# A change to a kernel

A Trainium2 kernel in raw Bass. Each change is traced through the code before it is run; then its result is given, and at the end why.

## The inputs

From the reference program:

~~~python
kernel_name = 'mk_early_fusion_d4_tok_img256_r4_21d20f'
~~~

The reference program's inputs, by name, type and shape:

~~~text
x: float32 [64, 64, 64, 3]
txt: float32 [64, 32, 64]
L0_tok_input_grid: float32 [64, 64, 2]
L0_tok_P_w: float32 [5, 32]
L0_tok_P_b: float32 [32]
L0_tok_spec_wr: float32 [4, 32, 32, 16, 16]
L0_tok_spec_wi: float32 [4, 32, 32, 16, 16]
L0_tok_conv_w: float32 [4, 32, 32, 3, 3]
L0_tok_conv_b: float32 [4, 32]
L0_tok_Q1_w: float32 [32, 32]
L0_tok_Q1_b: float32 [32]
L0_tok_Q2_w: float32 [32, 1]
L0_tok_Q2_b: float32 [1]
L0_attn_Wq: float32 [64, 512]
L0_attn_bq: float32 [512]
L0_attn_Wk: float32 [64, 512]
L0_attn_bk: float32 [512]
L0_attn_Wv: float32 [64, 512]
L0_attn_bv: float32 [512]
L0_attn_Wu: float32 [512, 64]
L0_attn_bu: float32 [64]
L0_ffn_gate_w: float32 [64, 16]
L0_ffn_gate_b: float32 [16]
L0_ffn_w1: float32 [16, 64, 128]
L0_ffn_b1: float32 [16, 128]
L0_ffn_w2: float32 [16, 128, 64]
L0_ffn_b2: float32 [16, 64]
L0_ffn_gamma: float32 [64]
L0_ffn_beta: float32 [64]
L1_attn_W_qk: float32 [2, 64, 64]
L1_attn_b_qk: float32 [2, 64]
L1_attn_W_v: float32 [64, 64]
L1_attn_b_v: float32 [64]
L1_attn_gamma: float32 [64]
L1_attn_beta: float32 [64]
L1_ffn_gate_w: float32 [64, 8]
L1_ffn_gate_b: float32 [8]
L1_ffn_w1: float32 [8, 64, 256]
L1_ffn_b1: float32 [8, 256]
L1_ffn_w2: float32 [8, 256, 64]
L1_ffn_b2: float32 [8, 64]
L2_attn_e: float32 [4, 512, 64]
L2_attn_p: float32 [512, 64]
L2_attn_ln_scale: float32 [64]
L2_attn_W_q: float32 [8, 64, 64]
L2_attn_W_k: float32 [8, 64, 64]
L2_attn_W_v: float32 [8, 64, 64]
L2_attn_W_o: float32 [64, 512]
L2_attn_gamma: float32 [1, 8, 1, 1]
L2_ffn_sW1: float32 [64, 64]
L2_ffn_sb1: float32 [64]
L2_ffn_sW2: float32 [64, 128]
L2_ffn_sb2: float32 [128]
L2_ffn_sW3: float32 [128, 64]
L2_ffn_sb3: float32 [64]
L2_ffn_eW1: float32 [4, 64, 128]
L2_ffn_eb1: float32 [4, 128]
L2_ffn_eW2: float32 [4, 128, 64]
L2_ffn_eb2: float32 [4, 64]
L2_ffn_eW3: float32 [4, 64, 64]
L2_ffn_eb3: float32 [4, 64]
L2_ffn_gW: float32 [64, 4]
L2_ffn_gb: float32 [4]
L3_attn_Wq: float32 [64, 64]
L3_attn_Wk: float32 [64, 64]
L3_attn_Wv: float32 [64, 64]
L3_attn_w_mlp: float32 [32]
L3_attn_b_mlp: float32 [1]
L3_ffn_Wq_pk: float32 [64, 512]
L3_ffn_pk_keys: float32 [2, 64, 8, 32]
L3_ffn_Wq: float32 [64, 512]
L3_ffn_keys_table: float32 [32768, 64]
L3_ffn_values_table: float32 [32768, 64]
L3_ffn_Wo: float32 [512, 64]
~~~

## The kernel

This version passes the check below. Parts that the changes do not touch are left out, as marked.

~~~python
import itertools
from contextlib import ExitStack
import concourse.bass as bass
from concourse import mybir
F32 = mybir.dt.float32
BF16 = mybir.dt.bfloat16
ALU = mybir.AluOpType
ACT = mybir.ActivationFunctionType
AX = mybir.AxisListType
T, S, E, G = 96, 64, 64, 4
NG = S // G
TG = T * G
EPS = 1e-5
# ... lines 14 to 19 left out
    def sem(self, name):
        self.sems.append(self.enter_context(self.nc.semaphore(name)))
        return self.sems[-1]
# ... lines 23 to 39 left out
    def __init__(self, eng, sem, n, per, first=0):
        self.eng, self.sem, self.n, self.per, self.k, self.first = eng, sem, n, per, 0, first
# ... lines 42 to 49 left out
    def done(self):
        assert self.k == self.per, f"{self.k} links, not {self.per}"
def group_of(H, g):
    return H[:, bass.ds(G * g, G), :]
def over(x, n):
    return x.unsqueeze(2).to_broadcast([x.shape[0], x.shape[1], n])
class Norm:
    LINKS = 6
    def __init__(self, ctx, nc, tag):
        self.st = ctx.enter_context(nc.sbuf_tensor(f"{tag}_st", [T, 5, G], F32))
        self.xc = ctx.enter_context(nc.sbuf_tensor(f"{tag}_xc", [T, G, E], F32))
        self.xn = ctx.enter_context(nc.sbuf_tensor(f"{tag}_xn", [T, G, 128], F32))
        self.xt = ctx.enter_context(nc.sbuf_tensor(f"{tag}_xt", [E + 1, TG], F32))
        self.var_ready = ctx.sem(f"{tag}_var_ready")
        self.std_ready = ctx.sem(f"{tag}_std_ready")
        self.xn_ready = ctx.sem(f"{tag}_xn_ready")
        self.turned = ctx.sem(f"{tag}_turned")
        self.xt_ready = ctx.sem(f"{tag}_xt_ready")
    def pads(self, dve, link):
        link(dve.memset(self.xn[:], 0.0))
        link(dve.memset(self.xn[:, :, E:E + 1], 1.0))
    def moments(self, dve, link, x, ready):
        st, xc, sq = self.st, self.xc, self.xn[:, :, 0:E]
# ... lines 73 to 79 left out
        st, xc, sq = self.st, self.xc, self.xn[:, :, 0:E]
# ... lines 81 to 92 left out
    def vector(self, dve, link, x, n, scale=None):
# ... lines 94 to 104 left out
    def tensor(self, pe, n, bank, ident):
        pe.wait_ge(self.xn_ready, n + 1)
        for s in range(G):
            mm = pe.transpose(bank[:, T * s:T * s + T], self.xn[:, s, :], ident[0:T, 0:T])
        mm.then_inc(self.turned, 1)
# ... lines 110 to 112 left out
    def deviation(self, act, n):
        act.wait_ge(self.var_ready, n + 1)
        act.activation(self.st[:, 3], self.st[:, 2], ACT.Sqrt).then_inc(self.std_ready, 1)
    def copy_turned(self, act, n, bank):
        act.wait_ge(self.turned, n + 1)
        act.activation(self.xt[:], bank[0:E + 1, 0:TG], ACT.Copy).then_inc(self.xt_ready, 1)
def build_tokenizer(nc, d, H, gp_sems):
    NG, NB, PIX, LAYERS = 16, 8, 4096, 4
# ... lines 121 to 124 left out
        def sb(name, shape):
            return ctx.enter_context(nc.sbuf_tensor(f"ft_{name}", shape, F32))
        def ps(name):
            return ctx.enter_context(nc.psum_tensor(f"ft_{name}", [128, 512], F32))
        def sem(name):
            return ctx.sem(f"ft_{name}")
# ... lines 131 to 137 left out
        ident = sb("ident", [128, 128])
# ... lines 139 to 143 left out
        consts = [(ident, "ident"), (dft_w, "dft_w"), (dft_h, "dft_h"), (conv_0, "conv_0"), (lift_t, "lift_t"),
                  (conv_w, "conv_w"), (conv_b, "conv_b"), (q1_w, "q1_w"), (q1_b, "q1_b"), (q2_w, "q2_w"), (q2_b, "q2_b"),
                  (inv_h, "inv_h"), (inv_w, "inv_w")]
# ... lines 147 to 149 left out
        xt = sb("xt", [128, 2, 512])
# ... lines 151 to 164 left out
        consts_in, txt_in, border_out, pad_zero = sem("consts_in"), sem("txt_in"), sem("border_out"), sem("pad_zero")
# ... lines 166 to 179 left out
        xt_done, xt_ready, line_done, line_ready = sem("xt_done"), sem("xt_ready"), sem("line_done"), sem("line_ready")
# ... lines 181 to 634 left out
            def keep_turned(m):
                dve.wait_ge(ot_done, m + 1)
                if m >= 1:
                    dve.wait_ge(z_done, 2 * m)
                dve.tensor_copy(flat(ot[:]), pb[1][:]).then_inc(ot_ready, 1)
# ... lines 640 to 719 left out
        def sb(name, shape, dtype=F32):
            return ctx.enter_context(nc.sbuf_tensor(f"{tag}_{name}", shape, dtype))
        def sem(name):
            return ctx.sem(f"{tag}_{name}")
# ... lines 724 to 726 left out
        ident = sb("ident", [128, 128])
        wqk, wv, wo = sb("wqk", [128, 8, 128]), sb("wv", [128, 512]), sb("wo", [128, 4, E])
        consts = [(ident, "ident"), (wqk, f"{tag}_wqk"), (wv, f"{tag}_wv"), (wo, f"{tag}_wo")]
# ... lines 730 to 732 left out
            q2, k2 = sb("sq", [128, 2, 4, 2, 2 * T]), sb("sk", [128, 2, 4, 2, 2 * T])
# ... lines 734 to 739 left out
        st, xc, sq = sb("st", [T, 4, PER_CHUNK]), sb("xc", [T, PER_CHUNK, E]), sb("xsq", [T, PER_CHUNK, E])
        xn = sb("xn", [T, 2, PER_CHUNK, E])
        xt = sb("xt", [128, 2, 2, T])
# ... lines 743 to 746 left out
        consts_in, cast, bias_done, bias_ready = sem("consts_in"), sem("cast"), sem("bias_done"), sem("bias_ready")
        chain_dve, chain_att = sem("chain_dve"), sem("chain_att")
        var_ready, std_ready, xn_ready, h_based = sem("var_ready"), sem("std_ready"), sem("xn_ready"), sem("h_based")
        turned, xt_ready = sem("turned"), sem("xt_ready")
# ... lines 751 to 753 left out
        o_done, o_ready, y_done, h_ready = sem("o_done"), sem("o_ready"), sem("y_done"), sem("h_ready")
# ... lines 755 to 826 left out
            def turn(i):
                for b in range(2):
                    take(f"t{b}", pt_ready, i + 1)
                pe.wait_ge(p_ready, i + 1)
                for h in range(HEADS):
                    j = h // 2
                    mm = pe.transpose(PT[0:T, h % 2, T * j:T * j + T], p[:, i % R, h % 2, T * j:T * j + T], ident[0:T, 0:T])
                mm.then_inc(pt_done, 1)
# ... lines 835 to 874 left out
            def deviation(c):
                act.wait_ge(var_ready, c + 1)
                act.activation(st[:, 3], st[:, 2], ACT.Sqrt).then_inc(std_ready, 1)
# ... lines 878 to 964 left out
            def front(m, item, bank):
                if item in (9, 10):
                    j = item - 9
                    dve.wait_ge(v_done, 2 * m + j + 1)
                    dve.tensor_copy(v[:, m % 2, 2 * j:2 * j + 2, :], bank[0:T]).then_inc(v_ready, 1)
# ... lines 970 to 984 left out
            def keep_turned(i):
                dve.wait_ge(pt_done, i + 1)
                dve.tensor_copy(pt[:, i % 2], PT[0:T, :, 0:384]).then_inc(pt_ready, 1)
            def add(i):
                dve.wait_ge(y_done, i + 1)
                if not gauss and i % PER_CHUNK == 0:
                    dve.wait_ge(h_based, i // PER_CHUNK + 1)
                dve.tensor_tensor(H[:, i, :], H[:, i, :], Z[0:T, 1, 0:E], ALU.add).then_inc(h_ready, 1)
# ... lines 993 to 1021 left out
    PAD, MARK = -1e30, -3e38
    def __init__(self, ctx, nc, tag, experts):
        def sb(name, shape):
            return ctx.enter_context(nc.sbuf_tensor(f"{tag}_{name}", shape, F32))
        def sem(name):
            return ctx.sem(f"{tag}_{name}")
        self.x, self.w = experts, experts + 8
        self.val = sb("val", [T, G, self.w])
        self.mark = sb("mark", [T, G, self.w])
        self.top8 = sb("top8", [T, G, 8])
        self.find = sb("find", [T, G, 8])
        self.ex = sb("ex", [T, G, experts])
        self.small = sb("small", [T, 2, G])
        self.spare = sb("spare", [T, 3])
        self.comb = sb("comb", [T, G, 128])
        self.combt = sb("combt", [128, TG])
        self.exp_in, self.exp_out = sem("exp_in"), sem("exp_out")
        self.logits_done = sem("logits_done")
        self.comb_ready, self.comb_turned, self.combt_ready = sem("comb_ready"), sem("comb_turned"), sem("combt_ready")
    def pads(self, dve, link):
        link(dve.memset(self.val[:], self.PAD))
        link(dve.memset(self.find[:], self.PAD))
        link(dve.memset(self.comb[:], 0.0))
# ... lines 1045 to 1052 left out
    def exponential(self, act, count):
        act.wait_ge(self.exp_in, count)
        act.activation(self.ex[:], self.ex[:], ACT.Exp).then_inc(self.exp_out, 1)
# ... lines 1056 to 1078 left out
    def logits(self, pe, bank, xt, gate):
        for s in range(G):
            mm = pe.matmul(bank[0:T, 16 * s:16 * s + self.x], xt[:, T * s:T * s + T], gate[:],
                           start=True, stop=True)
        mm.then_inc(self.logits_done, 1)
    def turn(self, pe, n, bank, ident):
        pe.wait_ge(self.comb_ready, n + 1)
        for s in range(G):
            mm = pe.transpose(bank[:, T * s:T * s + T], self.comb[:, s, :], ident[0:T, 0:T])
        mm.then_inc(self.comb_turned, 1)
    def turned(self, act, n, bank, bf16=None):
        act.wait_ge(self.comb_turned, n + 1)
        if bf16 is not None:
            act.activation(bf16[:], bank[:, 0:TG], ACT.Copy)
        act.activation(self.combt[:], bank[:, 0:TG], ACT.Copy).then_inc(self.combt_ready, 1)
def build_routed_mlp(nc, d, H, tag, experts, capacity):
    X, FH, Q = experts, 16 // experts, 4
# ... lines 1096 to 1108 left out
    PAD, MARK = -1e30, -3e38
    W = X + 8
    with Stage(nc) as ctx:
        def sb(name, shape):
            return ctx.enter_context(nc.sbuf_tensor(f"{tag}_{name}", shape, F32))
        def sem(name):
            return ctx.sem(f"{tag}_{name}")
        psum = [ctx.enter_context(nc.psum_tensor(f"{tag}_ps{k}", [128, 512], F32)) for k in range(4)]
        misc, fin, Y = psum[0], psum[1], psum[2:4]
        HB = [ctx.enter_context(nc.psum_tensor(f"{tag}_hb{k}", [128, 2, 512], F32)) for k in range(2)]
        scratch = nc.dram_tensor(f"{tag}_share_scratch", [NG, X, 4, T], F32).ap()
        ident, twice = sb("ident", [128, 128]), sb("twice", [128, E])
        gate, gate_b = sb("gate", [128, 2 * X]), sb("gate_b", [T, X])
        w1, b1, w2 = sb("w1", [128, 16, 128]), sb("b1", [128, 16]), sb("w2", [128, 16, E])
        b2 = sb("b2", [4 * X, G * E])
        consts = [(ident, "ident"), (twice, "twice"), (gate, f"{tag}_gate"), (gate_b, f"{tag}_gate_b"),
                  (w1, f"{tag}_w1"), (b1, f"{tag}_b1"), (w2, f"{tag}_w2"), (b2, f"{tag}_b2")]
        st, xc, sq = sb("st", [T, 4, Q * G]), sb("xc", [T, Q * G, E]), sb("sq", [T, Q * G, E])
        xn = sb("xn", [T, 2, Q * G, E])
        xt = sb("xt", [128, RING, 2, T])
        share = sb("share", [128, RING, PAIRS, TG])
        combt = sb("combt", [4 * X, RING, T])
        hw = sb("hw", [128, 4, TG])
        part, acc = sb("part", [128, 4, TG]), sb("acc", [128, 2, TG])
        val, mark = sb("val", [T, G, W]), sb("mark", [T, G, W])
        top8, find = sb("top8", [T, G, 8]), sb("find", [T, G, 8])
        ex, small, spare = sb("ex", [T, G, X]), sb("small", [T, 2, G]), sb("spare", [T, 3])
        comb = sb("comb", [T, 2, 2, X])
# ... lines 1137 to 1143 left out
            before, kept = sb("before", [T, G + 1, X]), sb("kept", [T, G, X])
# ... lines 1145 to 1147 left out
        consts_in, chain_dve, chain_pool = sem("consts_in"), sem("chain_dve"), sem("chain_pool")
        xn_ready, turned, xt_ready = sem("xn_ready"), sem("turned"), sem("xt_ready")
        logits_done, exp_in, exp_out = sem("logits_done"), sem("exp_in"), sem("exp_out")
        comb_ready, comb_turned, combt_ready = sem("comb_ready"), sem("comb_turned"), sem("combt_ready")
        share_out, share_in = sem("share_out"), [sem(f"share_in{u}") for u in range(RING)]
        h_done, hw_ready, out_done = sem("h_done"), sem("hw_ready"), sem("out_done")
# ... lines 1154 to 1271 left out
            def relu(n, q):
                act.wait_ge(h_done, 16 * n + q + 1)
                if 8 * n + q // 2 >= 2:
                    act.wait_ge(out_done, 8 * n + q // 2 - 1)
                act.activation(hw[:, q % 4].rearrange("p (h t) -> p h t", h=2), HB[q % 2][:, :, 0:2 * T],
                               ACT.Relu, bias=b1[:, expert_block(q):expert_block(q) + 1]).then_inc(hw_ready, 1)
            def deviation(c):
                act.wait_ge(var_ready, c + 1)
                act.activation(st[:, 3], st[:, 2], ACT.Sqrt).then_inc(std_ready, 1)
# ... lines 1281 to 1338 left out
        def _(dve):
# ... lines 1340 to 1356 left out
            def normalise(c):
                yield from moments(H[:, Q * G * c:Q * G * (c + 1), :], st, xc, var_ready)
                dve.wait_ge(std_ready, c + 1)
                chain(dve.reciprocal(st[:, 1], st[:, 3]))
                dve.tensor_tensor(xn[:, c % 2], xc[:], over(st[:, 1], E), ALU.mult).then_inc(xn_ready, 1)
                dve.wait_ge(xn_ready, c + 1)
                yield
# ... lines 1364 to 1381 left out
            def front(m):
# ... lines 1383 to 1401 left out
                else:
# ... lines 1403 to 1411 left out
                    for s in range(G):
                        ins = dve.tensor_tensor(before[:, s + 1], before[:, s], mark[:, s, 0:X], ALU.add)
# ... lines 1414 to 1464 left out
            for n in range(NG):
# ... lines 1466 to 1468 left out
                if r == 0 and n // Q + 1 < NG // Q:
                    norm = normalise(n // Q + 1)
# ... lines 1471 to 1500 left out
def build_linear_attention(nc, d, H):
    with Stage(nc) as ctx:
        def sb(name, shape):
            return ctx.enter_context(nc.sbuf_tensor(f"l1_{name}", shape, F32))
        def sem(name):
            return ctx.sem(f"l1_{name}")
        psum = [ctx.enter_context(nc.psum_tensor(f"l1_ps{k}", [128, 512], F32)) for k in range(6)]
        misc, QK, VB, EB, LB, OB = psum
        norm = Norm(ctx, nc, "l1n")
# ... lines 1510 to 1518 left out
        consts = [(ident, "ident"), (wq, "l1_wq"), (wk, "l1_wk"), (wv, "l1_wv"), (gamma, "l1_gamma"),
                  (beta, "l1_beta")]
        consts_in, link_dve, link_norm = sem("consts_in"), sem("link_dve"), sem("link_norm")
# ... lines 1522 to 1533 left out
        def _(sp):
            for dst, name in consts:
                sp.dma_start(dst[:], d[name]).then_inc(consts_in, 16)
        @block.tensor
        def _(pe):
            pe.wait_ge(consts_in, 16 * len(consts))
            with pe.Fori(0, NG) as n:
                norm.tensor(pe, n, misc, ident)
                pe.wait_ge(norm.xt_ready, n + 1)
# ... lines 1543 to 1545 left out
                pe.matmul(QK[0:E, 0:TG], wk[:], norm.xt[:], start=True, stop=True).then_inc(k_done, 1)
                pe.wait_ge(e_out, n + 1)
                pe.matmul(LB[0:E, 0:TG], wq[:], norm.xt[:], start=True, stop=True).then_inc(q_done, 1)
# ... lines 1549 to 1566 left out
        def _(act):
            def group(n, last):
                norm.copy_turned(act, n, misc)
                act.wait_ge(v_done, n + 1)
                act.activation(vtok[:], VB[0:T, 0:G * E].rearrange("p (s e) -> p s e", s=G), ACT.Copy).then_inc(v_ready, 1)
                act.wait_ge(e_in, n + 1)
                act.activation(ek[:], ek[:], ACT.Exp).then_inc(e_out, 1)
# ... lines 1574 to 1576 left out
                act.activation(qall[:, bass.ds(n, 1), :].rearrange("p o t -> p (o t)"), LB[0:E, 0:TG], ACT.Copy).then_inc(q_ready, 1)
                act.wait_ge(e_turned, n + 1)
                act.activation(etok[:], EB[0:T, 0:G * E].rearrange("p (s e) -> p s e", s=G), ACT.Copy).then_inc(etok_ready, 1)
# ... lines 1580 to 1584 left out
            act.activation(bn[:, 3:4], bn[:, 2:3], ACT.Sqrt).then_inc(bstd_ready, 1)
            with act.Fori(0, NG) as n:
                act.wait_ge(o_done, BASE + n)
                act.wait_ge(q_ready, NG)
                act.activation(qg[:], qall[:, bass.ds(n, 1), :].rearrange("p o t -> p (o t)"), ACT.Copy).then_inc(qg_ready, 1)
        @block.vector
        def _(dve):
            setup = Link(dve, link_dve, 0, 2)
            norm.pads(dve, setup)
            dve.wait_ge(consts_in, 16 * len(consts))
            def group(n, last):
# ... lines 1596 to 1601 left out
                dve.tensor_tensor(ek[:], keys, over(top[:], T), ALU.subtract).then_inc(e_in, 1)
# ... lines 1603 to 1621 left out
            link(dve.tensor_reduce(bn[:, 0:1], flat, AX.X, ALU.add))
            link(dve.tensor_scalar(bn[:, 0:1], bn[:, 0:1], size, None, ALU.mult))
            link(dve.tensor_scalar(flat, flat, bn[:, 0:1], None, ALU.subtract))
            link(dve.tensor_tensor(cflat, flat, flat, ALU.mult))
            link(dve.tensor_reduce(bn[:, 1:2], cflat, AX.X, ALU.add))
            dve.tensor_scalar(bn[:, 2:3], bn[:, 1:2], size, EPS, ALU.mult, ALU.add).then_inc(bvar_ready, 1)
            dve.wait_ge(bstd_ready, 1)
            link(dve.reciprocal(bn[:, 4:5], bn[:, 3:4]))
            link(dve.tensor_tensor(bn[:, 5:6], bn[:, 4:5], gamma[:], ALU.mult))
            dve.tensor_scalar(flat, flat, bn[:, 5:6], beta[:], ALU.mult, ALU.add).then_inc(bn_ready, 1)
            with dve.Fori(0, NG) as n:
                h = group_of(H, n)
                dve.wait_ge(o_done, BASE + n + 1)
                dve.tensor_tensor(h, h, OB[0:T, 0:G * E].rearrange("p (s e) -> p s e", s=G), ALU.add).then_inc(h_done, 1)
                dve.wait_ge(h_done, BASE + n + 1)
# ... lines 1637 to 1798 stand in the diff
    PER_CHUNK = 4 * G
    share = {x: [h for h in range(HALVES) if DIFF_OWNERS[h] == x] for x in "DA"}
    with Stage(nc) as ctx:
        def sb(name, shape):
            return ctx.enter_context(nc.sbuf_tensor(f"a3_{name}", shape, F32))
        def sem(name):
            return ctx.sem(f"a3_{name}")
        psum = [ctx.enter_context(nc.psum_tensor(f"a3_ps{k}", [128, 512], F32)) for k in range(8)]
        SC, TS, PT, O, F = psum[0:3], psum[3], psum[4], psum[5], psum[6:8]
# ... lines 1808 to 1811 left out
        consts = [(ident, "ident"), (wq, "a3_wq"), (wk, "a3_wk"), (wv, "a3_wv"), (ws, "a3_ws"), (wrep, "a3_wrep"),
                  (kmask, "a3_kmask"), (bm, "a3_bm")]
        st, xc, sq = sb("st", [T, 4, PER_CHUNK]), sb("xc", [T, PER_CHUNK, E]), sb("sq", [T, PER_CHUNK, E])
        xn, xt = sb("xn", [T, 2, PER_CHUNK, E]), sb("xt", [128, 2, 2, T])
# ... lines 1816 to 1823 left out
        consts_in, chain_dve, chain_top = sem("consts_in"), sem("chain_dve"), sem("chain_top")
        var_ready, std_ready, xn_ready = sem("var_ready"), sem("std_ready"), sem("xn_ready")
        turned, xt_ready, qk_done, qk_ready = sem("turned"), sem("xt_ready"), sem("qk_done"), sem("qk_ready")
# ... lines 1827 to 1835 left out
        live = lambda i: 0 <= i < PAIRS
# ... lines 1837 to 1845 left out
        def _(sp):
            for dst, name in consts:
                sp.dma_start(dst[:], d[name]).then_inc(consts_in, 16)
        @block.tensor
        def _(pe):
            last_read = {}
            def take(bank, sem_, count):
                if bank in last_read:
                    pe.wait_ge(*last_read[bank])
                last_read[bank] = (sem_, count)
            def first(m):
                take("f0", xt_ready, m + 1)
                pe.wait_ge(xn_ready, m // 4 + 1)
# ... lines 1859 to 1862 left out
                mm.then_inc(turned, 1)
                yield
                take("f1", qk_ready, m + 1)
                pe.wait_ge(xt_ready, m + 1)
# ... lines 1867 to 1871 left out
            def second(m):
# ... lines 1873 to 1882 left out
            def half(i, h):
# ... lines 1884 to 1888 left out
                for x in range(4):
                    kk = 4 * (h % 2) + x
                    for j in range(4):
                        mm = pe.matmul(SC[r][32 * j:32 * j + 32, 0:T], ws[:, kk, :],
                                       far[:, i % 2, h, 4 * x + j, :], start=(kk == 0), stop=(kk == 7),
                                       skip_group_check=True)
# ... lines 1895 to 1901 left out
            def turn_shares(i):
                take("pt", pt_ready, i + 1)
                pe.wait_ge(exp_done, i + 1)
                for c in range(4):
                    mm = pe.transpose(PT[0:T, T * c:T * c + T], p[:, i % 2, c, :], ident[0:T, 0:T])
                mm.then_inc(pt_done, 1)
# ... lines 1908 to 1915 left out
            pe.wait_ge(consts_in, 16 * len(consts))
# ... lines 1917 to 1919 left out
            for i in range(PAIRS + 3):
                m = second_of(i) if i % 2 == 0 else first_of(i)
                steps = (second if i % 2 == 0 else first)(m) if m < NG else iter(())
# ... lines 1923 to 1934 left out
        def _(act):
            def deviation(c):
                act.wait_ge(var_ready, c + 1)
                act.activation(st[:, 3], st[:, 2], ACT.Sqrt).then_inc(std_ready, 1)
            def first(m):
# ... lines 1940 to 1949 left out
            def apart(i):
                for h in share["A"]:
                    free_half(act, i, h)
                    for k in range(KEYS):
                        key = KEYS * h + k
                        e = act.activation(far[:, i % 2, h, k, :], qk[:, i // 2 % 3, 0, i % 2], ACT.Relu,
                                           bias=nk[:, i // 2 % 3, i % 2, key:key + 1])
# ... lines 1957 to 1978 left out
            def keep_shares(i):
                act.wait_ge(pt_done, i + 1)
                act.activation(pt[:, i % 2].rearrange("t c k -> t (c k)"), PT[0:T, 0:384], ACT.Copy).then_inc(pt_ready, 1)
# ... lines 1982 to 2012 left out
            def add(i):
                pool.wait_ge(o_ready, i + 1)
                for k in range(2):
                    h = H[:, 2 * i + k, :].rearrange("t (x g) -> t g x", g=2)
                    e = pool.tensor_tensor(h, h, o[:, i % 2, 2 * k:2 * k + 2, :], ALU.add)
                e.then_inc(h_ready, 1)
# ... lines 2019 to 2053 left out
            def best(i):
                dve.wait_ge(ts_done, i + 1)
                if i >= 2:
                    dve.wait_ge(exp_done, i - 1)
                src = TS[0:T, 0:384].rearrange("t (k c) -> t c k", c=4)
                tops(dve.tensor_reduce(top[:, i % 2], src, AX.X, ALU.max))
                dve.tensor_scalar(top[:, i % 2], top[:, i % 2], -1.0, None, ALU.mult).then_inc(top_ready, 1)
# ... lines 2061 to 2102 left out
def build_product_keys(nc, d, H):
    TOP, HALF = 16, 64
# ... lines 2105 to 2112 left out
    with Stage(nc) as ctx:
        def sb(name, shape, dtype=F32):
            return ctx.enter_context(nc.sbuf_tensor(f"pk_{name}", shape, dtype))
        def sem(name):
            return ctx.sem(f"pk_{name}")
        SC = [ctx.enter_context(nc.psum_tensor(f"pk_sc{k}", [128, 2, 512], F32)) for k in range(2)]
# ... lines 2119 to 2498 left out
            def keep_turned(k):
                for b in range(2):
                    act.wait_ge(pt_done, 2 * k + b + 1)
                    act.activation(pt[:, b].rearrange("t j k -> t (j k)"), (X, Y)[b][0:T, 0:384], ACT.Copy).then_inc(pt_ready, 1)
# ... lines 2503 to 2570 left out
        def _(dve):
            setup, rank, att = Link(dve, link_dve, 0, 0), Link(dve, link_rank, 0, 0), Link(dve, link_att, 0, 0)
            setup(dve.memset(shift[:], SHIFT))
            def moments():
                CHUNK = 16
# ... lines 2576 to 2660 left out
            def weigh(g):
                dve.wait_ge(ex_ready, g + 1)
                if g >= 3:
                    dve.wait_ge(kv_step, g - 2)
                dve.scalar_tensor_tensor(wt[:, g % 3], SC[g % 2][:, :, 0:TG], 0.0, ex[:, g % 2], ALU.is_ge, ALU.mult
                                         ).then_inc(wt_ready, 1)
# ... lines 2667 to 2706 left out
            now = iter(())
            for g in range(LAST):
                weigh(g)
                beside(g // SLOTS, g % SLOTS // 32, g % 32)
                for m in (g // SLOTS + 1, g // SLOTS + 2):
                    for b in range(BLOCKS):
                        at = g - SLOTS * (m - 1) - RANK_AT[b]
                        if m < NG and not in_front(m, b) and 0 <= at < RANK_FOR:
                            if at == 0:
                                now = ranks(m, b)
# ... lines 2717 to 2728 left out
def early_fusion_kernel(nc, d, out):
    with ExitStack() as ctx:
        H = ctx.enter_context(nc.sbuf_tensor("H", [96, 64, 64], F32))
# ... lines 2732 to 2750 left out
def constants(inputs):
# ... lines 2752 to 2817 left out
    def with_bias(w, b):
        return np.concatenate([w, b.reshape(1, -1)], axis=0)
    def rows(x, n=96):
        return np.ascontiguousarray(np.broadcast_to(x, (n,) + x.shape))
# ... lines 2822 to 2834 left out
    def routed(tag, gate_w, gate_b, w1, b1, w2, b2):
        x, _, fl = w1.shape
        n = fl // 128
        gate, out_b = np.zeros((2, 64, 2, x), f), np.zeros((4, x, 4, 64), f)
# ... lines 2839 to 2842 left out
        d[tag + "_gate_b"] = rows(gate_b)
        d[tag + "_w1"] = np.tile(w1.transpose(1, 0, 2).reshape(64, x * n, 128), (2, 1, 1))
        d[tag + "_b1"] = np.ascontiguousarray(b1.reshape(x * n, 128).transpose(1, 0))
        d[tag + "_w2"] = np.ascontiguousarray(w2.reshape(x * n, 128, 64).transpose(1, 0, 2))
    d["twice"] = np.tile(np.eye(64, dtype=f), (2, 1))
    routed("f0", *[a["L0_ffn_" + k] for k in ("gate_w", "gate_b", "w1", "b1", "w2", "b2")])
    d["f0_gamma"], d["f0_beta"] = rows(a["L0_ffn_gamma"]), rows(a["L0_ffn_beta"])
    routed("f1", *[a["L1_ffn_" + k] for k in ("gate_w", "gate_b", "w1", "b1", "w2", "b2")])
    d["l1_wq"] = with_bias(a["L1_attn_W_qk"][0], a["L1_attn_b_qk"][0])
    d["l1_wk"] = with_bias(a["L1_attn_W_qk"][1], a["L1_attn_b_qk"][1])
    d["l1_wv"] = with_bias(a["L1_attn_W_v"], a["L1_attn_b_v"])
    d["l1_gamma"] = a["L1_attn_gamma"].reshape(64, 1)
    d["l1_beta"] = a["L1_attn_beta"].reshape(64, 1)
    heads = lambda w: np.ascontiguousarray(w.transpose(1, 0, 2)).reshape(64, 512)
    d["a2_wqk"] = twice_rows(np.concatenate([heads(a["L2_attn_W_q"]), heads(a["L2_attn_W_k"])], axis=1)).reshape(128, 8, 128)
    d["a2_wv"] = twice_rows(heads(a["L2_attn_W_v"]))
    d["a2_wo"] = np.ascontiguousarray(a["L2_attn_W_o"].transpose(1, 0).reshape(4, 128, 64).transpose(1, 0, 2))
    d["a2_scale"] = np.tile(a["L2_attn_ln_scale"], 2).reshape(128, 1)
# ... lines 2861 to 2877 stand in the diff
        return both.reshape(128, 128)
    d["a3_wq"] = blocks(a["L3_attn_Wq"].transpose(1, 0))
    d["a3_wk"] = blocks(a["L3_attn_Wk"].transpose(1, 0))
    d["a3_wv"] = blocks(a["L3_attn_Wv"].reshape(32, 2, 64).transpose(2, 1, 0).reshape(64, 64))
    ws, wrep = np.zeros((4, 32, 8, 8, 4), f), np.zeros((4, 32, 32, 4), f)
    kmask = np.zeros((4, 8, 4, 3, 8, 4), f)
# ... lines 2884 to 2892 left out
    d["a3_bm"] = rows(a["L3_attn_b_mlp"], 128)
# ... lines 2894 to 2930 left out
~~~

## The check

Each version is built for the chip and then run in the instruction-level simulator with its race detector on. The run must end, and the outputs must be finite and agree with the reference within bounds. A version can fail by a data race, a semaphore race, a deadlock, NaN or inf, wrong values, a read of memory that it has not written, or a refusal by the build. The simulator fills memory that was never written with NaN and refuses most reads of bytes that still belong to an earlier tile.

## Change 1, to the kernel above

~~~diff
--- before.py
+++ after.py
@@ -1637,162 +1637,297 @@
 def build_gauss_attention(nc, d, H):
     build_attention(nc, d, H, "a2", True)
 def build_mlp2(nc, d, H):
-    UNITS, X = 5, 4
+    X, Q = 4, 4
+    PAD, MARK = -1e30, -3e38
+    W = X + 8
     with Stage(nc) as ctx:
         def sb(name, shape):
             return ctx.enter_context(nc.sbuf_tensor(f"f2_{name}", shape, F32))
         def sem(name):
             return ctx.sem(f"f2_{name}")
         psum = [ctx.enter_context(nc.psum_tensor(f"f2_ps{k}", [128, 512], F32)) for k in range(8)]
-        misc, Y, H1, H2, CB = psum[0], psum[1], psum[2:4], psum[4:6], psum[6:8]
-        norm = Norm(ctx, nc, "f2n")
-        route = Router(ctx, nc, "f2r", X)
-        ident, gate = sb("ident", [128, 128]), sb("gate", [E + 1, X])
-        w1, w2, b2 = sb("w1", [E + 1, UNITS, 128]), sb("w2", [128, UNITS, 128]), sb("b2", [128, UNITS])
-        w3, b3, pick = sb("w3", [128, UNITS, E]), sb("b3", [UNITS, E]), sb("pick", [UNITS, UNITS, 128])
-        r1, r2, hw = sb("r1", [128, 2, TG]), sb("r2", [128, 2, TG]), sb("hw", [128, 2, TG])
-        consts = [(ident, "ident"), (gate, "f2_gate"), (w1, "f2_w1"), (w2, "f2_w2"), (b2, "f2_b2"),
-                  (w3, "f2_w3"), (b3, "f2_b3"), (pick, "f2_pick")]
-        consts_in, link_dve, link_front, xt_carried = (
-            sem("consts_in"), sem("link_dve"), sem("link_front"), sem("xt_carried"))
+        H1, H2, P, SH, misc, turn_bank = psum[0:2], psum[2], psum[3:5], psum[5], psum[6], psum[7]
+        ident, gate, gate_b = sb("ident", [128, 128]), sb("gate", [E, X]), sb("gate_b", [T, X])
+        w1, b1 = sb("w1", [128, 3, 128]), sb("b1", [128, 5])
+        w2p, w2s, b2 = sb("w2p", [128, 4, 64]), sb("w2s", [64, 128]), sb("b2", [128, 3])
+        w3p, w3s, b3 = sb("w3p", [128, 2, 128]), sb("w3s", [128, E]), sb("b3", [G * (X + 1), G * E])
+        consts = [(ident, "ident"), (gate, "f2_gate"), (gate_b, "f2_gate_b"), (w1, "f2_w1"), (b1, "f2_b1"),
+                  (w2p, "f2_w2p"), (w2s, "f2_w2s"), (b2, "f2_b2"), (w3p, "f2_w3p"), (w3s, "f2_w3s"), (b3, "f2_b3")]
+        st, xc, sq = sb("st", [T, 4, Q * G]), sb("xc", [T, Q * G, E]), sb("sq", [T, Q * G, E])
+        xn, xt = sb("xn", [T, 2, Q * G, 2, E]), sb("xt", [128, 2, TG])
+        r1, r2 = sb("r1", [128, 5, TG]), sb("r2", [128, 3, TG])
+        tmp, acc = sb("tmp", [T, 2, G, 2, E]), sb("acc", [T, G, E])
+        val, mark = sb("val", [T, G, W]), sb("mark", [T, G, W])
+        top8, find = sb("top8", [T, G, 8]), sb("find", [T, G, 8])
+        ex, small, spare = sb("ex", [T, G, X]), sb("small", [T, 2, G]), sb("spare", [T, 2])
+        comb, combt = sb("comb", [T, 2, G, X + 1]), sb("combt", [G * (X + 1), 2, T])
+        consts_in, chain_dve = sem("consts_in"), sem("chain_dve")
+        var_ready, std_ready, xn_ready, turned, xt_ready = (
+            sem("var_ready"), sem("std_ready"), sem("xn_ready"), sem("turned"), sem("xt_ready"))
+        logits_done, logits_read, exp_in, exp_out = sem("logits_done"), sem("logits_read"), sem("exp_in"), sem("exp_out")
+        comb_ready, comb_turned, combt_ready = sem("comb_ready"), sem("comb_turned"), sem("combt_ready")
         h1_done, r1_ready, h2_done, r2_ready = sem("h1_done"), sem("r1_ready"), sem("h2_done"), sem("r2_ready")
-        c_done, hw_ready, y_part, y_done = sem("c_done"), sem("hw_ready"), sem("y_part"), sem("y_done")
+        out_done, prod_ready, shared_done, shared_read = (
+            sem("out_done"), sem("prod_ready"), sem("shared_done"), sem("shared_read"))
         block = ctx.block()
-        per_front = Norm.LINKS + 4 + 4 + 4
-        xt = sb("xt", [E + 1, TG])
-        pe_at, act_at, dve_at = (3, 4), (1, 3, 4, 5), (0, 0, 1, 3, 4, 4, 4)
-        first = 6
+        FIRST, SHARED, SECOND = range(3)
+        live = lambda n: 0 <= n < NG
         @block.sync
         def _(sp):
             for dst, name in consts:
                 sp.dma_start(dst[:], d[name]).then_inc(consts_in, 16)
         @block.tensor
         def _(pe):
+            def turn(m):
+                pe.wait_ge(xn_ready, m // Q + 1)
+                if m >= 1:
+                    pe.wait_ge(logits_read, m)
+                for s in range(G):
+                    mm = pe.transpose(misc[:, T * s:T * s + T],
+                                      xn[:, m // Q % 2, G * (m % Q) + s].rearrange("t i e -> t (i e)"), ident[0:T, 0:T])
+                mm.then_inc(turned, 1)
+            def logits(m):
+                pe.wait_ge(xt_ready, m + 1)
+                for s in range(G):
+                    mm = pe.matmul(misc[0:T, TG + X * s:TG + X * s + X], xt[0:64, m % 2, T * s:T * s + T], gate[:],
+                                   start=True, stop=True)
+                mm.then_inc(logits_done, 1)
+            def hidden(n, p):
+                pe.wait_ge(xt_ready, n + 1)
+                if n + p >= 1:
+                    pe.wait_ge(r1_ready, 5 * n + 3 * p)
+                for i in range(2):
+                    rows = slice(64 * i, 64 * i + 64)
+                    mm = pe.matmul(H1[i][:, 0:TG], w1[rows, 1 + p, :], xt[rows, n % 2, :], start=True, stop=True)
+                mm.then_inc(h1_done, 1)
+            def hidden_shared(n):
+                pe.wait_ge(r1_ready, 5 * n + 1)
+                pe.matmul(H1[0][0:64, 0:TG], w1[0:64, 0, 0:64], xt[0:64, n % 2, :], start=True, stop=True).then_inc(h1_done, 1)
+            def second(n, k):
+                if 3 * n + k >= 1:
+                    pe.wait_ge(r2_ready, 3 * n + k)
+                pe.wait_ge(r1_ready, 5 * n + (2, 3, 5)[k])
+                if k == SHARED:
+                    mm = pe.matmul(H2[:, 0:TG], w2s[:], r1[0:64, 4, :], start=True, stop=True)
+                else:
+                    for i in range(2):
+                        mm = pe.matmul(H2[64 * i:64 * i + 64, 0:TG], w2p[:, k + i, :], r1[:, k + i, :], start=True, stop=True,
+                                       skip_group_check=True)
+                mm.then_inc(h2_done, 1)
+            def out(n, k):
+                pe.wait_ge(r2_ready, 3 * n + k + 1)
+                if n >= 1:
+                    if k == SHARED:
+                        pe.wait_ge(shared_read, n)
+                    else:
+                        pe.wait_ge(prod_ready, 2 * (n - 1) + k // 2 + 1)
+                for s in range(G):
+                    if k == SHARED:
+                        mm = pe.matmul(SH[0:T, E * s:E * s + E], r2[:, k, T * s:T * s + T], w3s[:], start=(s == 0), stop=False,
+                                       skip_group_check=True)
+                    else:
+                        mm = pe.matmul(P[k // 2][0:T, 128 * s:128 * s + 128], r2[:, k, T * s:T * s + T], w3p[:, k // 2, :],
+                                       start=True, stop=True)
+                mm.then_inc(out_done, 1)
+            def turn_shares(n):
+                pe.wait_ge(comb_ready, n + 1)
+                if n >= 1:
+                    pe.wait_ge(combt_ready, n)
+                pe.transpose(turn_bank[0:G * (X + 1), 0:T], comb[:, n % 2].rearrange("t s x -> t (s x)"), ident[0:T, 0:T]
+                             ).then_inc(comb_turned, 1)
+            def bias(n):
+                pe.wait_ge(combt_ready, n + 1)
+                pe.matmul(SH[0:T, 0:G * E], combt[:, n % 2, :], b3[:], start=False, stop=True, skip_group_check=True
+                          ).then_inc(shared_done, 1)
             pe.wait_ge(consts_in, 16 * len(consts))
-            def front(m):
-                norm.tensor(pe, m, misc, ident)
-                yield
-                pe.wait_ge(norm.xt_ready, m + 1)
-                route.logits(pe, misc, norm.xt, gate)
-                yield
-            def units(n, steps):
-                pe.wait_ge(xt_carried, n + 1)
-                for e in range(UNITS + 2):
-                    base = UNITS * n
-                    if e < UNITS:
-                        if e >= 2:
-                            pe.wait_ge(r1_ready, base + e - 1)
-                        pe.matmul(H1[e % 2][:, 0:TG], w1[:, e, :], xt[:], start=True, stop=True).then_inc(h1_done, 1)
-                    if 1 <= e <= UNITS:
-                        k = e - 1
-                        pe.wait_ge(r1_ready, base + k + 1)
-                        if k >= 2:
-                            pe.wait_ge(r2_ready, base + k - 1)
-                            pe.wait_ge(hw_ready, base + k - 1)
-                        pe.matmul(H2[k % 2][:, 0:TG], w2[:, k, :], r1[:, k % 2], start=True, stop=True).then_inc(h2_done, 1)
-                        if k == 0:
-                            pe.wait_ge(route.combt_ready, n + 1)
-                        pe.matmul(CB[k % 2][:, 0:TG], pick[:, k, :], route.combt[0:UNITS, :],
-                                  start=True, stop=True).then_inc(c_done, 1)
-                    if e >= 2:
-                        k = e - 2
-                        pe.wait_ge(hw_ready, base + k + 1)
-                        for s in range(G):
-                            mm = pe.matmul(Y[0:T, E * s:E * s + E], hw[:, k % 2, T * s:T * s + T], w3[:, k, :],
-                                           start=(k == 0 and s == 0), stop=False, skip_group_check=True)
-                        mm.then_inc(y_part, 1)
-                    for _ in range(pe_at.count(e)):
-                        next(steps, None)
-                for s in range(G):
-                    mm = pe.matmul(Y[0:T, E * s:E * s + E], route.combt[0:UNITS, T * s:T * s + T], b3[:],
-                                   start=False, stop=True, skip_group_check=True)
-                mm.then_inc(y_done, 1)
-            for _ in front(0):
-                pass
-            route.turn(pe, 0, misc, ident)
-            with pe.Fori(0, NG - 1) as n:
-                units(n, front(n + 1))
-                route.turn(pe, n + 1, misc, ident)
-            units(NG - 1, iter(()))
+            turn(0)
+            logits(0)
+            for n in range(NG + 1):
+                now, last = live(n), live(n - 1)
+                if now:
+                    hidden(n, 0)
+                if last:
+                    second(n - 1, SECOND)
+                    out(n - 1, FIRST)
+                if now:
+                    hidden_shared(n)
+                if live(n + 1):
+                    turn(n + 1)
+                if now:
+                    second(n, FIRST)
+                if last:
+                    out(n - 1, SHARED)
+                    turn_shares(n - 1)
+                if now:
+                    hidden(n, 1)
+                if live(n + 1):
+                    logits(n + 1)
+                if last:
+                    out(n - 1, SECOND)
+                if now:
+                    second(n, SHARED)
+                if last:
+                    bias(n - 1)
         @block.scalar
         def _(act):
+            def keep_turned(m):
+                act.wait_ge(turned, m + 1)
+                act.activation(xt[:, m % 2], misc[:, 0:TG], ACT.Copy).then_inc(xt_ready, 1)
+            def exponential(count):
+                act.wait_ge(exp_in, count)
+                act.activation(ex[:], ex[:], ACT.Exp).then_inc(exp_out, 1)
+            def relu(n, p):
+                act.wait_ge(h1_done, 3 * n + 2 * p + 1)
+                if n >= 1:
+                    act.wait_ge(h2_done, 3 * (n - 1) + 2 * p + 1)
+                for i in range(2):
+                    x = 2 * p + i
+                    act.activation(r1[:, x], H1[i][:, 0:TG], ACT.Relu, bias=b1[:, x:x + 1]).then_inc(r1_ready, 1)
+            def relu_shared(n):
+                act.wait_ge(h1_done, 3 * n + 2)
+                if n >= 1:
+                    act.wait_ge(h2_done, 3 * (n - 1) + 2)
+                act.activation(r1[0:64, 4], H1[0][0:64, 0:TG], ACT.Relu, bias=b1[0:64, 4:5]).then_inc(r1_ready, 1)
+            def relu_second(n, k):
+                act.wait_ge(h2_done, 3 * n + k + 1)
+                if n >= 1:
+                    act.wait_ge(out_done, 3 * (n - 1) + k + 1)
+                act.activation(r2[:, k], H2[:, 0:TG], ACT.Relu, bias=b2[:, k:k + 1]).then_inc(r2_ready, 1)
+            def keep_shares(n):
+                act.wait_ge(comb_turned, n + 1)
+                if n >= 2:
+                    act.wait_ge(shared_done, n - 1)
+                act.activation(combt[:, n % 2], turn_bank[0:G * (X + 1), 0:T], ACT.Copy).then_inc(combt_ready, 1)
+            def deviation(c):
+                act.wait_ge(var_ready, c + 1)
+                act.activation(st[:, 3], st[:, 2], ACT.Sqrt).then_inc(std_ready, 1)
+            deviation(0)
             act.wait_ge(consts_in, 16 * len(consts))
-            def front(m):
-                norm.deviation(act, m)
-                yield
-                norm.copy_turned(act, m, misc)
-                yield
-                route.exponential(act, 2 * m + 1)
-                yield
-                route.exponential(act, 2 * m + 2)
-                yield
-            def carry(m):
-                act.wait_ge(norm.xt_ready, m + 1)
-                act.activation(xt[:], norm.xt[:], ACT.Copy).then_inc(xt_carried, 1)
-            def units(n, steps):
-                for e in range(UNITS + 1):
-                    base = UNITS * n
-                    if e < UNITS:
-                        act.wait_ge(h1_done, base + e + 1)
-                        if e >= 2:
-                            act.wait_ge(h2_done, base + e - 1)
-                        act.activation(r1[:, e % 2], H1[e % 2][:, 0:TG], ACT.Relu).then_inc(r1_ready, 1)
-                    if e >= 1:
-                        k = e - 1
-                        act.wait_ge(h2_done, base + k + 1)
-                        if k >= 2:
-                            act.wait_ge(hw_ready, base + k - 1)
-                        act.activation(r2[:, k % 2], H2[k % 2][:, 0:TG], ACT.Relu, bias=b2[:, k:k + 1]).then_inc(r2_ready, 1)
-                    for _ in range(act_at.count(e)):
-                        next(steps, None)
-            for _ in front(0):
-                pass
-            carry(0)
-            route.turned(act, 0, misc)
-            with act.Fori(0, NG - 1) as n:
-                units(n, front(n + 1))
-                carry(n + 1)
-                act.wait_ge(y_done, n + 1)
-                route.turned(act, n + 1, misc)
-            units(NG - 1, iter(()))
+            keep_turned(0)
+            for n in range(NG + 1):
+                now, last = live(n), live(n - 1)
+                if now:
+                    relu(n, 0)
+                    exponential(2 * n + 1)
+                if last:
+                    relu_second(n - 1, SECOND)
+                if now:
+                    relu_shared(n)
+                if live(n + 1):
+                    keep_turned(n + 1)
+                if now:
+                    relu_second(n, FIRST)
+                if last:
+                    keep_shares(n - 1)
+                if now:
+                    relu(n, 1)
+                    exponential(2 * n + 2)
+                    relu_second(n, SHARED)
+                if n % Q == 1 and n // Q + 1 < NG // Q:
+                    deviation(n // Q + 1)
         @block.vector
         def _(dve):
-            setup = Link(dve, link_dve, 0, first)
-            norm.pads(dve, setup)
-            route.pads(dve, setup)
-            setup(dve.memset(route.comb[:, :, X:X + 1], 1.0))
-            setup.done()
+            chain = Link(dve, chain_dve, 0, 0)
+            def normalise(c):
+                x = H[:, Q * G * c:Q * G * (c + 1), :]
+                chain(dve.tensor_reduce(st[:, 0], x, AX.X, ALU.add))
+                chain(dve.tensor_scalar(st[:, 0], st[:, 0], 1.0 / E, None, ALU.mult))
+                yield
+                chain(dve.tensor_tensor(xc[:], x, over(st[:, 0], E), ALU.subtract))
+                yield
+                chain(dve.tensor_tensor(sq[:], xc[:], xc[:], ALU.mult))
+                yield
+                chain(dve.tensor_reduce(st[:, 1], sq[:], AX.X, ALU.add))
+                dve.tensor_scalar(st[:, 2], st[:, 1], 1.0 / E, EPS, ALU.mult, ALU.add).then_inc(var_ready, 1)
+                yield
+                dve.wait_ge(std_ready, c + 1)
+                chain(dve.reciprocal(st[:, 1], st[:, 3]))
+                if c >= 2:
+                    dve.wait_ge(turned, Q * (c - 1))
+                for i in range(2):
+                    e = dve.tensor_tensor(xn[:, c % 2, :, i, :], xc[:], over(st[:, 1], E), ALU.mult)
+                e.then_inc(xn_ready, 1)
+                dve.wait_ge(xn_ready, c + 1)
+                yield
+            def scores(m):
+                dve.wait_ge(logits_done, m + 1)
+                src = misc[0:T, TG:TG + G * X].rearrange("t (s x) -> t s x", s=G)
+                dve.tensor_tensor(ex[:], src, gate_b[:].unsqueeze(1).to_broadcast([T, G, X]), ALU.add).then_inc(logits_read, 1)
+                dve.wait_ge(logits_read, m + 1)
+                chain(dve.tensor_reduce(small[:, 0], ex[:], AX.X, ALU.max))
+                dve.tensor_tensor(ex[:], ex[:], over(small[:, 0], X), ALU.subtract).then_inc(exp_in, 1)
+            def softmax(m):
+                dve.wait_ge(exp_out, 2 * m + 1)
+                chain(dve.tensor_reduce(small[:, 1], ex[:], AX.X, ALU.add))
+                chain(dve.reciprocal(small[:, 1], small[:, 1]))
+                chain(dve.tensor_tensor(val[:, :, 0:X], ex[:], over(small[:, 1], X), ALU.mult))
+            def best():
+                dve.memset(spare[:, 0:1], 0.0)
+                for s in range(G):
+                    last = dve.max(top8[:, s], val[:, s])
+                chain(last)
+                chain(dve.tensor_copy(find[:, :, 0:2], top8[:, :, 0:2]))
+            def choose():
+                dve.memset(spare[:, 1:2], 0.0)
+                for s in range(G):
+                    last = dve.match_replace(mark[:, s], find[:, s], val[:, s], MARK)
+                dve.tensor_copy(small[:, 0], top8[:, :, 0])
+                chain(last)
+                chain(dve.tensor_scalar(mark[:], mark[:], MARK / 2, None, ALU.is_lt))
+                dve.tensor_tensor(ex[:], val[:, :, 0:X], over(small[:, 0], X), ALU.subtract).then_inc(exp_in, 1)
+            def shares(m):
+                dve.wait_ge(exp_out, 2 * m + 2)
+                chain(dve.tensor_tensor(ex[:], ex[:], mark[:, :, 0:X], ALU.mult))
+                chain(dve.tensor_reduce(small[:, 1], ex[:], AX.X, ALU.add))
+                chain(dve.reciprocal(small[:, 1], small[:, 1]))
+                if m >= 2:
+                    dve.wait_ge(comb_turned, m - 1)
+                dve.tensor_tensor(comb[:, m % 2, :, 0:X], ex[:], over(small[:, 1], X), ALU.mult).then_inc(comb_ready, 1)
+            def weigh(n, p):
+                dve.wait_ge(out_done, 3 * n + 2 * p + 1)
+                if p == 0:
+                    dve.wait_ge(comb_ready, n + 1)
+                dve.tensor_tensor(tmp[:, p], P[p][0:T].rearrange("t (s i e) -> t s i e", s=G, i=2),
+                                  comb[:, n % 2, :, 2 * p:2 * p + 2].unsqueeze(3).to_broadcast([T, G, 2, E]), ALU.mult).then_inc(prod_ready, 1)
+            def add(n):
+                h = group_of(H, n)
+                dve.wait_ge(prod_ready, 2 * n + 2)
+                chain(dve.tensor_tensor(tmp[:, 0], tmp[:, 0], tmp[:, 1], ALU.add))
+                chain(dve.tensor_tensor(acc[:], tmp[:, 0, :, 0], tmp[:, 0, :, 1], ALU.add))
+                dve.wait_ge(shared_done, n + 1)
+                dve.tensor_tensor(acc[:], acc[:], SH[0:T, 0:G * E].rearrange("t (s e) -> t s e", s=G), ALU.add
+                                  ).then_inc(shared_read, 1)
+                dve.wait_ge(shared_read, n + 1)
+                chain(dve.tensor_tensor(h, h, acc[:], ALU.add))
+            for _ in normalise(0):
+                pass
+            chain(dve.memset(val[:], PAD))
+            chain(dve.memset(find[:], PAD))
+            chain(dve.memset(comb[:], 1.0))
             dve.wait_ge(consts_in, 16 * len(consts))
-            def front(m):
-                link = Link(dve, link_front, m, per_front)
-                yield from norm.steps(dve, link, group_of(H, m), m)
-                dve.wait_ge(route.logits_done, m + 1)
-                logits = misc[0:T, 0:16 * G].rearrange("p (s x) -> p s x", s=G)[:, :, 0:X]
-                yield from route.softmax_steps(dve, link, logits, 2 * m + 1, route.val[:, :, 0:X])
-                yield from route.choose_steps(dve, link, 2)
-                yield from route.share_steps(dve, link, 2 * m + 2, route.comb_ready)
-                link.done()
-                yield
-            def units(n, steps):
-                for e in range(UNITS):
-                    dve.wait_ge(r2_ready, UNITS * n + e + 1)
-                    dve.wait_ge(c_done, UNITS * n + e + 1)
-                    if e >= 2:
-                        dve.wait_ge(y_part, UNITS * n + e - 1)
-                    dve.tensor_tensor(hw[:, e % 2], r2[:, e % 2], CB[e % 2][:, 0:TG], ALU.mult).then_inc(hw_ready, 1)
-                    for _ in range(dve_at.count(e)):
-                        next(steps, None)
-                for _ in steps:
-                    assert False, "steps left after the units"
-                dve.wait_ge(y_done, n + 1)
-                h = group_of(H, n)
-                dve.tensor_tensor(h, h, Y[0:T, 0:G * E].rearrange("p (s e) -> p s e", s=G), ALU.add).then_inc(link_dve, 1)
-                dve.wait_ge(link_dve, first + n + 1)
-            for _ in front(0):
-                pass
-            with dve.Fori(0, NG - 1) as n:
-                units(n, front(n + 1))
-            units(NG - 1, iter(()))
+            scores(0)
+            norm = iter(())
+            for n in range(NG + 1):
+                now, last = live(n), live(n - 1)
+                if n % Q == 0 and n // Q + 1 < NG // Q:
+                    norm = normalise(n // Q + 1)
+                if last:
+                    weigh(n - 1, 0)
+                if now:
+                    softmax(n)
+                    best()
+                if last:
+                    weigh(n - 1, 1)
+                if now:
+                    choose()
+                for _ in range((2, 2, 1, 0)[n % Q]):
+                    next(norm, None)
+                if now:
+                    shares(n)
+                if live(n + 1):
+                    scores(n + 1)
+                if last:
+                    add(n - 1)
 DIFF_OWNERS = "DDADDD"
 def build_diff_attention(nc, d, H):
     PAIRS, HALVES, KEYS = S // 2, 6, 16
@@ -2861,17 +2996,21 @@
     by_parity = a["L2_attn_gamma"].reshape(4, 2).transpose(1, 0)
     d["a2_gamma"] = rows(np.repeat(by_parity[:, :, None], 96, axis=2).reshape(2, 384))
     d["ones128"] = np.ones((128, 96), f)
-    d["f2_gate"] = with_bias(a["L2_ffn_gW"], a["L2_ffn_gb"])
-    w1, w2, w3 = np.zeros((65, 5, 128), f), np.zeros((128, 5, 128), f), np.zeros((128, 5, 64), f)
-    b2, b3, pick = np.zeros((128, 5), f), np.zeros((5, 64), f), np.zeros((5, 5, 128), f)
-    w1[:, 0, 0:64] = with_bias(a["L2_ffn_sW1"], a["L2_ffn_sb1"])
-    w2[0:64, 0, :], b2[:, 0], w3[:, 0] = a["L2_ffn_sW2"], a["L2_ffn_sb2"], a["L2_ffn_sW3"]
-    b3[4], pick[4, 0] = a["L2_ffn_sb3"], 1
+    d["f2_gate"], d["f2_gate_b"] = a["L2_ffn_gW"], rows(a["L2_ffn_gb"])
+    w1, b1, b2 = np.zeros((2, 64, 3, 128), f), np.zeros((128, 5), f), np.zeros((2, 64, 3), f)
+    w1[0, :, 0, 0:64], b1[0:64, 4] = a["L2_ffn_sW1"], a["L2_ffn_sb1"]
+    w3, b3 = np.zeros((2, 64, 2, 2, 64), f), np.zeros((4, 5, 4, 64), f)
     for x in range(4):
-        w1[:, x + 1, :] = with_bias(a["L2_ffn_eW1"][x], a["L2_ffn_eb1"][x])
-        w2[:, x + 1, 0:64], b2[0:64, x + 1] = a["L2_ffn_eW2"][x], a["L2_ffn_eb2"][x]
-        w3[0:64, x + 1], b3[x], pick[x, x + 1] = a["L2_ffn_eW3"][x], a["L2_ffn_eb3"][x], 1
-    d["f2_w1"], d["f2_w2"], d["f2_w3"], d["f2_b2"], d["f2_b3"], d["f2_pick"] = w1, w2, w3, b2, b3, pick
+        w1[x % 2, :, 1 + x // 2], b1[:, x] = a["L2_ffn_eW1"][x], a["L2_ffn_eb1"][x]
+        b2[x % 2, :, 2 * (x // 2)] = a["L2_ffn_eb2"][x]
+        w3[x % 2, :, x // 2, x % 2] = a["L2_ffn_eW3"][x]
+    b2 = b2.reshape(128, 3)
+    b2[:, 1] = a["L2_ffn_sb2"]
+    for s in range(4):
+        b3[s, 0:4, s], b3[s, 4, s] = a["L2_ffn_eb3"], a["L2_ffn_sb3"]
+    d["f2_w1"], d["f2_b1"], d["f2_b2"] = w1.reshape(128, 3, 128), b1, b2
+    d["f2_w2p"], d["f2_w2s"] = np.ascontiguousarray(a["L2_ffn_eW2"].transpose(1, 0, 2)), a["L2_ffn_sW2"]
+    d["f2_w3p"], d["f2_w3s"], d["f2_b3"] = w3.reshape(128, 2, 128), a["L2_ffn_sW3"], b3.reshape(20, 256)
     def blocks(w):
         both = np.zeros((2, 64, 2, 64), f)
         both[0, :, 0], both[1, :, 1] = w, w
~~~

### Trace

1. Hunks in order.
 - `build_mlp2` header: `UNITS`, `Norm` and `Router` leave; `Q = 4`, `W = 12` enter. The eight banks become H1 (0,1), H2 (2), P (3,4), SH (5), misc (6), turn_bank (7).
 - Buffers and constants: new `w1..b3`, `xn` [T,2,16,2,64], `xt` [128,2,384], `r1`, `r2`, `tmp`, `acc`, `comb` [T,2,4,5], `combt` [20,2,96], and new semaphores.
 - PE, ACT and DVE programs: rewritten as a static software pipeline of 17 trips.
 - `constants`: the `f2_*` arrays are rebuilt.

2. Shapes of constants. `w1.reshape(128,3,128)`, b1 (128,5), `eW2.transpose(1,0,2)` (128,4,64), `w3.reshape(128,2,128)` and b3 (20,256) all match their `sb` shapes. Expert x sits in half x%2 and pair x//2. `hidden(n,p)` uses `w1[rows, 1 + p]`, so half i is expert 2p+i; `relu` stores `r1[:, 2p+i]`; `second` uses `w2p[:, k + i]` with k=2p, the same expert. The output block is i, and `weigh` multiplies by `comb[..., 2p:2p+2]`. Shared weights use slot 0 of w1, `r1[0:64, 4]`, and `b2[:, 1]`. The arithmetic agrees.

3. Bias. `comb` rearranged "t s x -> t (s x)" gives rows 5s+x, and b3 is indexed [s,x,s',e] in the same order; column 4 stays 1.0 from `memset(comb[:], 1.0)`, since `shares` writes only `0:X`. Correct.

4. Does SH accumulate rightly? `out(n,SHARED)` has `start=(s == 0)`, which clears the bits of the bank over partitions 0–95; s=1..3 find clear bits and overwrite; `bias` with `start=False` adds over all 256 columns. No other group opens SH between. That is the sharing idiom the Trainium skill gives on the PSUM page (one first_mm per bank).

5. Array tiling. `hidden` issues row tiles at 0 and 64, but to H1[0] and H1[1], separate banks; `hidden_shared` uses row tile 0 into H1[0], as the earlier H1[0] writer did. `second` writes partitions 0:64 and 64:128 of H2, which are column tiles and may share a bank. Start partitions 0 and 64 are legal. The last matmul's increment covers the first because matmuls complete in program order (TensorE page of the Trainium skill).

6. H1 and r1 counts. r1_ready per group: relu 0 gives 2, shared 3, relu 1 gives 5. `hidden(n,0)` waits 5n, `hidden_shared` 5n+1 (H1[0] read), `hidden(n,1)` 5n+3; `second` waits 5n+2, 5n+3, 5n+5. h1_done per group: 1,2,3, waited as 3n+1, 3n+2, 3n+3. Overwriting r1 waits for h2_done of the previous group's matching k. These all match the loop order.

7. H2, r2, P. The second-layer order is n:FIRST, n:SHARED, then in trip n+1 n:SECOND, so 3n+k+1 holds on PE and ACT alike. `second` waits r2_ready 3n+k, the last H2 reader. out_done order is FIRST, SHARED, SECOND; `weigh` waits 3n+1 and 3n+3. P reuse waits prod_ready 2n-1 and 2n, which are `weigh(n-1,0)` and `weigh(n-1,1)`. SH reuse waits shared_read n.

8. misc and xt. Turned data is columns 0:384, logits 384:400, one bank. Can PE write while ACT or DVE reads? `logits(m)` waits xt_ready m+1, after ACT's read; `turn(m)` waits logits_read m, after DVE's read, and follows `logits(m-1)`. For `xt`, `keep_turned(n+1)` replaces group n-1; it waits `turned`, whose transpose is issued after `hidden(n-1,1)` and `logits(n-1)` and completes after them. Ordered.

9. xn. `normalise(c)` for c=2 waits turned 4, c=3 turned 8: the slot's earlier chunk is fully transposed. Both halves i are written, so the 128-column transpose reads no unwritten bytes. The generator has 5 yields; 2+2+1 steps finish it at n%4==2, ahead of `turn(4)` issued at n=3. At n%4==1 `var_ready` is given, and ACT's `deviation` at that trip's end answers it.

10. Routing. val has 4 scores and 8 PADs; find has 2 tops and 6 PADs, so `match_replace` marks the two tops and PAD columns that are never used. `mark[:, :, 0:X]` is the chosen mask. `tensor_copy(small[:, 0], ...)` lies before a chained `tensor_scalar` on mark, so the following subtract has a wait on a later instruction of that FIFO.

11. Suspicion: `shares(m)` ends with a read of `ex` for comb, and `scores(m+1)` writes `ex` with only `wait_ge(logits_done)` between. This is write-after-read on one queue. The Vector engine is strict FIFO and the next op does not start until the pipe empties when held; the stale hazard described on that engine is read-after-write. The write comes behind the read in lockstep order, so no read can see it. The comb result itself is waited for with `comb_ready` in `weigh(n,0)`.

12. tmp and acc: `add` chains its reads before the next `weigh` writes; `wait_ge(prod_ready, 2*n+2)` covers both products; `shared_read` is waited before acc is read again. comb slot reuse waits comb_turned m-1, and the reads of `weigh(m-2)` are covered by the `prod_ready` wait in `add(m-2)`, a trip earlier. combt reuse waits shared_done n-1.

13. Deadlock, trip 0. PE's turn(1) needs logits_read 1, given by `scores(0)` before DVE's loop. ACT's exp(1) needs scores(0); exp(2) needs choose(0), which needs only exp(1). `scores(1)` needs logits(1), needing keep_turned(1), placed before exp(2). No cycle.

14. Trip 1 and middle. DVE `weigh(n-1,1)` precedes `choose(n)` and needs `out(n-1,SECOND)`, which follows logits(n+1). Those need ACT's relu_shared, keep_turned(n+1) and relu_second(n-1,SECOND), all before exp(2n+2). `hidden(n,1)` needs only r1_ready 5n+3. So choose(n) is not required by anything ahead of it. `out(n-1,SHARED)` needs `add(n-2)`, in DVE's previous trip, fed by `bias(n-2)` at PE's previous trip end. Trip 16 holds only tails, among them second(15,SECOND), outs, turn_shares, bias, add. It drains.

15. Legality and space. Each DVE op has at most one PSUM input; `weigh` has three free dims (4,2,64). GpSimd is unused. The stage's SBUF is about 52 KiB plus H at 16 KiB, far below the limit; PSUM is exactly eight banks. `Link(dve, sem, 0, 0)` is used elsewhere in the same form, its body being left out.

16. Weighing: no fault found. The riskiest new access is the unwaited rewrite of `ex` in `scores`, closed by the Vector queue's order; next is misc shared by turns and logits, closed by `pe.wait_ge(logits_read, m)` and `pe.wait_ge(xt_ready, m + 1)`. The forecast is a pass.

Verdict before the run: it passes the check (chance of passing: 84 in 100).

### Result

The version failed with a data race.

~~~text
RaceCondition: Single-core race (core 0)
WRITE(f2_ex) without proper synchronization with prior op READ(f2_ex) which is DVE instruction #3483, but this WRITE is only synchronized with DVE instructions through #3482.
Prior Instruction I-50974 : DVE TensorTensor wait:S[f2_chain_dve]>=23 out=[dt.float32@f2_comb_set:[[40, 96], [5, 4], [1, 4]]] in=[dt.float32@f2_ex_set:[[16, 96], [1, 16]], dt.float32@f2_small_set+4:[[8, 96], [1, 4], [0, 4]]] op=AluOpType.mult  update:S[f2_comb_ready]++1
Current Instruction I-50976 : DVE TensorTensor wait:S[f2_logits_done]>=2 out=[dt.float32@f2_ex_set:[[16, 96], [1, 16]]] in=[dt.float32@f2_ps6_set+384:[[512, 96], [1, 16]], dt.float32@f2_gate_b_set:[[4, 96], [0, 4], [1, 4]]] op=AluOpType.add  update:S[f2_logits_read]++1
~~~

## Trying a fix

The message names two instructions on DVE. The prior one, #3483, is the last line of `shares(0)`: it reads `f2_ex`, writes `f2_comb` and raises `comb_ready`. The current one is the first operation of `scores(1)`, which overwrites `ex` after waiting only for `logits_done` at 2. That count reaches DVE through #3482, one short of the read. Step 11 of the trace singled out this pair and closed it by queue order, which the check does not accept. The added call `scores(n + 1)` right after `shares(n)` sets it off. A repair must make the overwrite wait for the completed read. `comb_ready` already marks it, at count m before `scores(m)`. In the other printed vector routines, reused buffers have a chained operation or a semaphore wait between last read and rewrite.

~~~diff
--- before.py
+++ after.py
@@ -1852,4 +1852,6 @@
             def scores(m):
                 dve.wait_ge(logits_done, m + 1)
+                if m >= 1:
+                    dve.wait_ge(comb_ready, m)
                 src = misc[0:T, TG:TG + G * X].rearrange("t (s x) -> t s x", s=G)
                 dve.tensor_tensor(ex[:], src, gate_b[:].unsqueeze(1).to_broadcast([T, G, X]), ALU.add).then_inc(logits_read, 1)
~~~

`shares(m - 1)` raises `comb_ready` to m before `scores(m)` is reached in the same queue, so the wait covers the read of `ex` and cannot deadlock. `scores(0)` has no earlier reader and skips it. No increment or buffer is added, so all counts stand. The risk left is a second fault later in the pipeline that this early stop hid; a recount of the H1, H2, P, SH, `misc` and `xn` waits finds none, so a pass is likely. Chance of passing: 88 in 100.

The patched version passed the check.

The patched version passed, so the added wait on `comb_ready` settles the reported pair, and the run shows no second fault behind it; it was not run on a chip. The coverage through #3482 in the message is not carried by `logits_done`, as the try says: `logits(1)` depends on nothing in `shares(0)`, and that coverage comes from the wait on `f2_chain_dve` that stands before the read itself. The patch cures the fault with exactly the missing order. It gives up only the freedom to issue the overwrite of `ex` before `shares(m - 1)` completes, and keeps the whole new pipeline. The printed lines show no other place to mend.

## Why change 1 failed

The rule that decides the case shows in the check's message: on the Vector engine an overwrite must be ordered after the earlier read by a wait or an explicit drain, even when both run on that engine. `logits_done` comes from the tensor engine and depends on nothing in `shares(0)`.

Before the change, `units` ended each trip with `dve.wait_ge(link_dve, first + n + 1)`. That wait is on an operation queued behind all of the front's steps, so it also covered the front's last read before the next front began. Between `front(0)` and `front(1)` that wait does not stand yet; there the first `dve.wait_ge(c_done, ...)` in `units` covers that read, since `c_done` follows `combt_ready`, `comb_turned` and `comb_ready`.

Harm on a chip is unclear. The Trainium skill's Vector engine page reports stale data for a read after a write on one engine; this is a write after a read, and strict queue order makes damage look unlikely.

The trace in hindsight. Step 11 stood on the faulty pair, named the one wait between, `wait_ge(logits_done)`, and then closed it with "The write comes behind the read in lockstep order, so no read can see it". It assumed that queue order satisfies the race detector. It also leaned on the pipe emptying "when held", without showing that this write is held.

The printed code pointed the other way. It pays for same-engine waits through `chain(...)`, and after `.then_inc(xn_ready, 1)` it adds `dve.wait_ge(xn_ready, c + 1)` before the next chunk rewrites `xc` and `st`. The patched version gives `comb_ready` such a wait before `scores` overwrites `ex`.

The closing remark that `comb_ready` is waited for in `weigh(n,0)` is true but too late: that runs in the next trip, after `scores(n + 1)` has overwritten `ex`. Step 16 named this access as riskiest and rested its closure on queue order again.

To carry over. When a rewritten Vector program reuses a small buffer across pipeline trips, find for each overwrite a semaphore wait that covers its last reader on the same engine, above all where that reader signals a semaphore other than the running chain. On the Vector engine queue order alone does not pass this check.
